# How the accumulated z block in PSUM is handed from the tensor engine to the scalar engine, and the semaphore that reports it

A Trainium2 kernel in raw Bass, reviewed for correctness before it was run.

## The reference

~~~python
import numpy as np
import jax
import jax.numpy as jnp
def _softmax(x, axis=-1):
    return jax.nn.softmax(x, axis=axis)
def _gelu(x):
    return jax.nn.gelu(x, approximate=True)
def _silu(x):
    return jax.nn.silu(x)
def _sigmoid(x):
    return jax.nn.sigmoid(x)
def _layernorm(x, axis=-1, eps=1e-05):
    m = jnp.mean(x, axis=axis, keepdims=True)
    v = jnp.var(x, axis=axis, keepdims=True)
    return (x - m) / jnp.sqrt(v + eps)
def _scatter_add(tgt, idx, src, axis=0):
    return tgt.at[idx].add(src)
def _segment_sum(src, seg, n):
    return jax.ops.segment_sum(src, seg, n)
kernel_name = 'mk_dlrm_tower_d1_rec_r8_2623c5'
def setup_inputs(seed: int=0):
    np.random.seed(seed)
    _w = jnp.asarray
    def _rec_inputs():
        import jax
        import jax.numpy as jnp
        _tk = jax.random.key(seed)
        dense_ctx = jax.random.normal(jax.random.fold_in(_tk, 190), (512, 16), jnp.float32)
        ids = jnp.stack([jax.random.randint(jax.random.fold_in(_tk, 200 + f), (512,), 0, v, jnp.int32) for f, v in enumerate([125000, 12500, 1000, 1000, 1000, 125000, 1250, 12500, 1250, 12500, 12500, 125000, 1000, 12500, 1250, 12500, 1250, 1000, 1250, 1250, 1250, 1250, 1250, 1250, 1000, 1250, 12500, 1000, 1000, 1000, 1250, 1250, 1000, 1000, 1000, 1000, 1000, 1000, 1250, 1250])], axis=1)
        tbl_0 = 0.05 * jax.random.normal(jax.random.fold_in(_tk, 500 + 0), (125000, 64), jnp.float32)
        tbl_1 = 0.05 * jax.random.normal(jax.random.fold_in(_tk, 500 + 1), (12500, 64), jnp.float32)
        tbl_2 = 0.05 * jax.random.normal(jax.random.fold_in(_tk, 500 + 2), (1000, 64), jnp.float32)
        tbl_3 = 0.05 * jax.random.normal(jax.random.fold_in(_tk, 500 + 3), (1000, 64), jnp.float32)
        tbl_4 = 0.05 * jax.random.normal(jax.random.fold_in(_tk, 500 + 4), (1000, 64), jnp.float32)
        tbl_5 = 0.05 * jax.random.normal(jax.random.fold_in(_tk, 500 + 5), (125000, 64), jnp.float32)
        tbl_6 = 0.05 * jax.random.normal(jax.random.fold_in(_tk, 500 + 6), (1250, 64), jnp.float32)
        tbl_7 = 0.05 * jax.random.normal(jax.random.fold_in(_tk, 500 + 7), (12500, 64), jnp.float32)
        tbl_8 = 0.05 * jax.random.normal(jax.random.fold_in(_tk, 500 + 8), (1250, 64), jnp.float32)
        tbl_9 = 0.05 * jax.random.normal(jax.random.fold_in(_tk, 500 + 9), (12500, 64), jnp.float32)
        tbl_10 = 0.05 * jax.random.normal(jax.random.fold_in(_tk, 500 + 10), (12500, 64), jnp.float32)
        tbl_11 = 0.05 * jax.random.normal(jax.random.fold_in(_tk, 500 + 11), (125000, 64), jnp.float32)
        tbl_12 = 0.05 * jax.random.normal(jax.random.fold_in(_tk, 500 + 12), (1000, 64), jnp.float32)
        tbl_13 = 0.05 * jax.random.normal(jax.random.fold_in(_tk, 500 + 13), (12500, 64), jnp.float32)
        tbl_14 = 0.05 * jax.random.normal(jax.random.fold_in(_tk, 500 + 14), (1250, 64), jnp.float32)
        tbl_15 = 0.05 * jax.random.normal(jax.random.fold_in(_tk, 500 + 15), (12500, 64), jnp.float32)
        tbl_16 = 0.05 * jax.random.normal(jax.random.fold_in(_tk, 500 + 16), (1250, 64), jnp.float32)
        tbl_17 = 0.05 * jax.random.normal(jax.random.fold_in(_tk, 500 + 17), (1000, 64), jnp.float32)
        tbl_18 = 0.05 * jax.random.normal(jax.random.fold_in(_tk, 500 + 18), (1250, 64), jnp.float32)
        tbl_19 = 0.05 * jax.random.normal(jax.random.fold_in(_tk, 500 + 19), (1250, 64), jnp.float32)
        tbl_20 = 0.05 * jax.random.normal(jax.random.fold_in(_tk, 500 + 20), (1250, 64), jnp.float32)
        tbl_21 = 0.05 * jax.random.normal(jax.random.fold_in(_tk, 500 + 21), (1250, 64), jnp.float32)
        tbl_22 = 0.05 * jax.random.normal(jax.random.fold_in(_tk, 500 + 22), (1250, 64), jnp.float32)
        tbl_23 = 0.05 * jax.random.normal(jax.random.fold_in(_tk, 500 + 23), (1250, 64), jnp.float32)
        tbl_24 = 0.05 * jax.random.normal(jax.random.fold_in(_tk, 500 + 24), (1000, 64), jnp.float32)
        tbl_25 = 0.05 * jax.random.normal(jax.random.fold_in(_tk, 500 + 25), (1250, 64), jnp.float32)
        tbl_26 = 0.05 * jax.random.normal(jax.random.fold_in(_tk, 500 + 26), (12500, 64), jnp.float32)
        tbl_27 = 0.05 * jax.random.normal(jax.random.fold_in(_tk, 500 + 27), (1000, 64), jnp.float32)
        tbl_28 = 0.05 * jax.random.normal(jax.random.fold_in(_tk, 500 + 28), (1000, 64), jnp.float32)
        tbl_29 = 0.05 * jax.random.normal(jax.random.fold_in(_tk, 500 + 29), (1000, 64), jnp.float32)
        tbl_30 = 0.05 * jax.random.normal(jax.random.fold_in(_tk, 500 + 30), (1250, 64), jnp.float32)
        tbl_31 = 0.05 * jax.random.normal(jax.random.fold_in(_tk, 500 + 31), (1250, 64), jnp.float32)
        tbl_32 = 0.05 * jax.random.normal(jax.random.fold_in(_tk, 500 + 32), (1000, 64), jnp.float32)
        tbl_33 = 0.05 * jax.random.normal(jax.random.fold_in(_tk, 500 + 33), (1000, 64), jnp.float32)
        tbl_34 = 0.05 * jax.random.normal(jax.random.fold_in(_tk, 500 + 34), (1000, 64), jnp.float32)
        tbl_35 = 0.05 * jax.random.normal(jax.random.fold_in(_tk, 500 + 35), (1000, 64), jnp.float32)
        tbl_36 = 0.05 * jax.random.normal(jax.random.fold_in(_tk, 500 + 36), (1000, 64), jnp.float32)
        tbl_37 = 0.05 * jax.random.normal(jax.random.fold_in(_tk, 500 + 37), (1000, 64), jnp.float32)
        tbl_38 = 0.05 * jax.random.normal(jax.random.fold_in(_tk, 500 + 38), (1250, 64), jnp.float32)
        tbl_39 = 0.05 * jax.random.normal(jax.random.fold_in(_tk, 500 + 39), (1250, 64), jnp.float32)
        _rk = jax.random.fold_in(_tk, 7)
        W_top1 = 0.0354441 * jax.random.normal(jax.random.fold_in(_tk, 801), (796, 512), jnp.float32)
        W_top2 = 0.0441942 * jax.random.normal(jax.random.fold_in(_tk, 802), (512, 256), jnp.float32)
        W_top3 = 0.0625 * jax.random.normal(jax.random.fold_in(_tk, 803), (256, 1), jnp.float32)
        b_top1 = jnp.zeros((512,), jnp.float32)
        b_top2 = jnp.zeros((256,), jnp.float32)
        return (dense_ctx, ids, tbl_0, tbl_1, tbl_2, tbl_3, tbl_4, tbl_5, tbl_6, tbl_7, tbl_8, tbl_9, tbl_10, tbl_11, tbl_12, tbl_13, tbl_14, tbl_15, tbl_16, tbl_17, tbl_18, tbl_19, tbl_20, tbl_21, tbl_22, tbl_23, tbl_24, tbl_25, tbl_26, tbl_27, tbl_28, tbl_29, tbl_30, tbl_31, tbl_32, tbl_33, tbl_34, tbl_35, tbl_36, tbl_37, tbl_38, tbl_39, W_top1, b_top1, W_top2, b_top2, W_top3)
    dense_ctx, ids, tbl_0, tbl_1, tbl_2, tbl_3, tbl_4, tbl_5, tbl_6, tbl_7, tbl_8, tbl_9, tbl_10, tbl_11, tbl_12, tbl_13, tbl_14, tbl_15, tbl_16, tbl_17, tbl_18, tbl_19, tbl_20, tbl_21, tbl_22, tbl_23, tbl_24, tbl_25, tbl_26, tbl_27, tbl_28, tbl_29, tbl_30, tbl_31, tbl_32, tbl_33, tbl_34, tbl_35, tbl_36, tbl_37, tbl_38, tbl_39, W_top1, b_top1, W_top2, b_top2, W_top3 = _rec_inputs()
    def _L0_rec_setup():
        import jax, jax.numpy as jnp
        import numpy as np
        def _pair_indices(num_fields):
            i_idx, j_idx = np.triu_indices(num_fields, k=1)
            return (jnp.asarray(i_idx), jnp.asarray(j_idx))
        key = jax.random.key(seed)
        k1, k2 = jax.random.split(key)
        B, F, D = (256, 40, 64)
        P = F * (F - 1) // 2
        x = jax.random.normal(k1, (B, F, D), dtype=jnp.float32)
        W = jax.random.normal(k2, (P, D, D), dtype=jnp.float32) * (1.0 / np.sqrt(D))
        return {'x': x, 'W': W}
    _L0_rec_all = _L0_rec_setup()
    _L0_rec_in = {k: v for k, v in _L0_rec_all.items() if k in ('W',)}
    del _L0_rec_all
    return {'dense_ctx': dense_ctx, 'ids': ids, 'tbl_0': tbl_0, 'tbl_1': tbl_1, 'tbl_2': tbl_2, 'tbl_3': tbl_3, 'tbl_4': tbl_4, 'tbl_5': tbl_5, 'tbl_6': tbl_6, 'tbl_7': tbl_7, 'tbl_8': tbl_8, 'tbl_9': tbl_9, 'tbl_10': tbl_10, 'tbl_11': tbl_11, 'tbl_12': tbl_12, 'tbl_13': tbl_13, 'tbl_14': tbl_14, 'tbl_15': tbl_15, 'tbl_16': tbl_16, 'tbl_17': tbl_17, 'tbl_18': tbl_18, 'tbl_19': tbl_19, 'tbl_20': tbl_20, 'tbl_21': tbl_21, 'tbl_22': tbl_22, 'tbl_23': tbl_23, 'tbl_24': tbl_24, 'tbl_25': tbl_25, 'tbl_26': tbl_26, 'tbl_27': tbl_27, 'tbl_28': tbl_28, 'tbl_29': tbl_29, 'tbl_30': tbl_30, 'tbl_31': tbl_31, 'tbl_32': tbl_32, 'tbl_33': tbl_33, 'tbl_34': tbl_34, 'tbl_35': tbl_35, 'tbl_36': tbl_36, 'tbl_37': tbl_37, 'tbl_38': tbl_38, 'tbl_39': tbl_39, 'W_top1': W_top1, 'b_top1': b_top1, 'W_top2': W_top2, 'b_top2': b_top2, 'W_top3': W_top3, 'L0_rec_W': _L0_rec_in['W']}
def reference(dense_ctx, ids, tbl_0, tbl_1, tbl_2, tbl_3, tbl_4, tbl_5, tbl_6, tbl_7, tbl_8, tbl_9, tbl_10, tbl_11, tbl_12, tbl_13, tbl_14, tbl_15, tbl_16, tbl_17, tbl_18, tbl_19, tbl_20, tbl_21, tbl_22, tbl_23, tbl_24, tbl_25, tbl_26, tbl_27, tbl_28, tbl_29, tbl_30, tbl_31, tbl_32, tbl_33, tbl_34, tbl_35, tbl_36, tbl_37, tbl_38, tbl_39, W_top1, b_top1, W_top2, b_top2, W_top3, L0_rec_W):
    import jax
    import jax.numpy as jnp
    def _L0_rec_ref(x, W):
        import jax, jax.numpy as jnp
        import numpy as np
        def _pair_indices(num_fields):
            i_idx, j_idx = np.triu_indices(num_fields, k=1)
            return (jnp.asarray(i_idx), jnp.asarray(j_idx))
        B, F, D = x.shape
        i_idx, j_idx = _pair_indices(F)
        vi = x[:, i_idx, :]
        vj = x[:, j_idx, :]
        viW = jnp.einsum('bpd,pde->bpe', vi, W)
        out = jnp.einsum('bpe,bpe->bp', viW, vj)
        return out
    e = jnp.stack([tbl_0[ids[:, 0]], tbl_1[ids[:, 1]], tbl_2[ids[:, 2]], tbl_3[ids[:, 3]], tbl_4[ids[:, 4]], tbl_5[ids[:, 5]], tbl_6[ids[:, 6]], tbl_7[ids[:, 7]], tbl_8[ids[:, 8]], tbl_9[ids[:, 9]], tbl_10[ids[:, 10]], tbl_11[ids[:, 11]], tbl_12[ids[:, 12]], tbl_13[ids[:, 13]], tbl_14[ids[:, 14]], tbl_15[ids[:, 15]], tbl_16[ids[:, 16]], tbl_17[ids[:, 17]], tbl_18[ids[:, 18]], tbl_19[ids[:, 19]], tbl_20[ids[:, 20]], tbl_21[ids[:, 21]], tbl_22[ids[:, 22]], tbl_23[ids[:, 23]], tbl_24[ids[:, 24]], tbl_25[ids[:, 25]], tbl_26[ids[:, 26]], tbl_27[ids[:, 27]], tbl_28[ids[:, 28]], tbl_29[ids[:, 29]], tbl_30[ids[:, 30]], tbl_31[ids[:, 31]], tbl_32[ids[:, 32]], tbl_33[ids[:, 33]], tbl_34[ids[:, 34]], tbl_35[ids[:, 35]], tbl_36[ids[:, 36]], tbl_37[ids[:, 37]], tbl_38[ids[:, 38]], tbl_39[ids[:, 39]]], axis=1)
    z = _L0_rec_ref(e, L0_rec_W)
    z = z.reshape(z.shape[0], -1)
    h = jnp.concatenate([z, dense_ctx], axis=1)
    h = jnp.maximum(h @ W_top1 + b_top1, 0.0)
    h = jnp.maximum(h @ W_top2 + b_top2, 0.0)
    y = h @ W_top3
    return y
_drawn_inputs = setup_inputs
def setup_inputs(seed=0):
    import zlib
    import numpy as np
    out = dict(_drawn_inputs(seed))
    spreads = {'b_top1': (0.0, 0.1), 'b_top2': (0.0, 0.1)}
    factors = {}
    for name, (base, spread) in spreads.items():
        noise = np.random.default_rng([zlib.crc32(name.encode()), seed]).standard_normal(out[name].shape)
        drawn = base * np.exp(spread * noise) if base else spread * noise
        out[name] = jnp.asarray(drawn.astype(out[name].dtype))
    for name, factor in factors.items():
        out[name] = (out[name] * factor).astype(out[name].dtype)
    return out
~~~

## The kernel before

This version passed the check below.

~~~python
from contextlib import ExitStack
import concourse.bass as bass
from concourse import mybir
F32 = mybir.dt.float32
F32R = mybir.dt.float32r
I32 = mybir.dt.int32
ALU = mybir.AluOpType
ACT = mybir.ActivationFunctionType
ROWS = 128
BANK = 512
FIELDS = 40
DIM = 64
BATCH = 512
DENSE = 16
BATCH_TILES = BATCH // ROWS
FIELD_PAIRS = FIELDS // 2
PAIRS = FIELDS * (FIELDS - 1) // 2
GROUP_SIZES = [4] * 6 + [8] * 2
ROUND = 4
QUAD = 32
GATHER_SLOTS = 4
RAW_SLOTS = 6
SPLIT_SLOTS = 4
Y_SLOTS = 3
P_SLOTS = 4
def pair_index(i, j):
    return i * FIELDS - i * (i + 1) // 2 + (j - i - 1)
class Plan:
    def __init__(self):
        self.tiles = []
        self.group_start = []
        a = 0
        for size in GROUP_SIZES:
            self.group_start.append(len(self.tiles) // ROUND)
            for i in range(a + size - 1):
                first = max(a, i + 1) // 2 * 2
                self.tiles += [(i, j) for j in range(first, a + size, 2)]
            a += size
        assert a == FIELDS and len(self.tiles) % ROUND == 0
        self.rounds = len(self.tiles) // ROUND
        self.halves = 2 * self.rounds
        self.group_start.append(self.rounds)
        self.rows = []
        block, fill, quad = 0, [0, 0, 0, QUAD], 0
        self.blocks = [[None] * ROWS]
        for q in range(DENSE):
            self.blocks[0][3 * QUAD + q] = PAIRS + q
        for i, j in self.tiles:
            n = 1 if i == j else 2
            free = [(quad + s) % 4 for s in range(4) if fill[(quad + s) % 4] + n <= QUAD]
            if not free:
                block, fill = block + 1, [0] * 4
                self.blocks.append([None] * ROWS)
                free = [quad]
            quad = free[0]
            row = fill[quad]
            self.rows.append((block, quad, row))
            for s in range(n):
                at = j + 1 if n == 1 else j + s
                self.blocks[block][quad * QUAD + row + s] = pair_index(i, at)
            fill[quad] += n
            quad = (quad + 1) % 4
        assert all(fill), "every quadrant of the last block must be written"
        self.block_last_half = [
            max(t for t in range(len(self.tiles)) if self.rows[t][0] == b) // 2 for b in range(len(self.blocks))
        ]
        self.split_round = []
        k = 0
        for g, size in enumerate(GROUP_SIZES):
            before = self.group_start[g] - (self.group_start[g - 1] if g else 0)
            m = size // 2
            for s in range(m):
                lead = 1 + (m - 1 - s) * min(3, before // m)
                self.split_round.append(max(0, self.group_start[g] - lead))
                k += 1
    def weight_runs(self, r):
        runs = []
        for s, (i, j) in enumerate(self.tiles[ROUND * r:ROUND * r + ROUND]):
            for e in range(2):
                p = max(0, pair_index(i, j + 1) - 1 + e)
                slot = 2 * s + e
                if runs and runs[-1][0] + runs[-1][1] == p:
                    runs[-1][1] += 1
                else:
                    runs.append([p, 1, slot])
        return runs
    def ops_of_half(self, h):
        (i0, j0), (i1, j1) = self.tiles[2 * h:2 * h + 2]
        return [(0, 2)] if j1 == j0 + 2 else [(0, 1), (1, 1)]
    def splits_on_pool(self, r):
        return r % 4 == 3 if r < 50 else r % 8 != 7
def dlrm_tower(nc, dense_ctx, ids, tables, W_top1, b_top1, W_top2, b_top2, W_top3, W, identity, selectors,
               w1_rows, out):
    plan = Plan()
    H1 = W_top1.shape[1]
    H2 = W_top2.shape[1]
    M1, M2 = H1 // ROWS, H2 // ROWS
    NBLK = len(plan.blocks)
    with ExitStack() as ctx:
        def sb(name, shape, dt=F32):
            return ctx.enter_context(nc.sbuf_tensor(name, shape, dt))
        def psum(name, shape):
            return ctx.enter_context(nc.psum_tensor(name, shape, F32))
        def sem(name):
            return ctx.enter_context(nc.semaphore(name))
        ids_sb = sb("ids_sb", [ROWS, BATCH_TILES, FIELDS], I32)
        w1_rows_sb = sb("w1_rows_sb", [ROWS, NBLK], I32)
        ident = sb("ident", [ROWS, ROWS])
        select = sb("select", [ROWS, 2, 2 * QUAD])
        dense = sb("dense", [ROWS, BATCH_TILES, QUAD])
        gathered = sb("gathered", [ROWS, GATHER_SLOTS, BATCH_TILES, 2 * DIM])
        x_full = sb("x_full", [ROWS, FIELD_PAIRS, BATCH])
        x_split = sb("x_split", [ROWS, FIELDS, BATCH], F32R)
        w_raw = sb("w_raw", [ROWS, RAW_SLOTS, 2 * ROUND, DIM])
        w_hi = sb("w_hi", [ROWS, SPLIT_SLOTS, ROUND * ROWS], F32R)
        w_lo = sb("w_lo", [ROWS, SPLIT_SLOTS, ROUND * ROWS], F32R)
        prod = sb("prod", [ROWS, P_SLOTS, 2, BATCH])
        zT = sb("zT", [ROWS, NBLK, BATCH])
        w1 = sb("w1", [ROWS, NBLK, H1])
        w2 = sb("w2", [ROWS, M1, H2])
        w3 = sb("w3", [ROWS, M2])
        b1 = sb("b1", [ROWS, M1])
        b2 = sb("b2", [ROWS, M2])
        h1 = x_full[:, 0:M1, :]
        h2 = x_full[:, M1:M1 + M2, :]
        y_row = x_full[0:1, M1 + M2, :]
        y_ps = psum("y_ps", [ROWS, Y_SLOTS, 2, BANK])
        z_ps = psum("z_ps", [ROWS, BANK])
        t_ps = psum("t_ps", [ROWS, BANK])
        h1_ps = [t_ps[:, :], y_ps[:, 0, 0, :], y_ps[:, 0, 1, :], y_ps[:, 1, 0, :]]
        h2_ps = [y_ps[:, 1, 1, :], y_ps[:, 2, 0, :]]
        out_ps = y_ps[0:1, 2, 1, :]
        assert M1 == len(h1_ps) and M2 == len(h2_ps)
        ids_loaded = sem("ids_loaded")
        tables_loaded = sem("tables_loaded")
        head_loaded = sem("head_loaded")
        dense_zeroed = sem("dense_zeroed")
        dense_loaded = sem("dense_loaded")
        w1_rows_loaded = sem("w1_rows_loaded")
        w1_loaded = sem("w1_loaded")
        fields_gathered = [sem(f"fields_gathered{s}") for s in range(GATHER_SLOTS)]
        fields_transposed = sem("fields_transposed")
        x_copied = sem("x_copied")
        x_ready = sem("x_ready")
        raw_loaded = [sem(f"raw_loaded{s}") for s in range(RAW_SLOTS)]
        hi_ready = sem("hi_ready")
        lo_ready_dve = sem("lo_ready_dve")
        lo_ready_pool = sem("lo_ready_pool")
        y_ready = sem("y_ready")
        prod_ready = sem("prod_ready")
        prod_used = sem("prod_used")
        z_summed = sem("z_summed")
        z_saved = sem("z_saved")
        h1_summed = sem("h1_summed")
        h1_ready = sem("h1_ready")
        h2_summed = sem("h2_summed")
        h2_ready = sem("h2_ready")
        out_summed = sem("out_summed")
        out_ready = sem("out_ready")
        out_stored = sem("out_stored")
        raw_count, issued = [], [0] * RAW_SLOTS
        runs = [plan.weight_runs(r) for r in range(plan.rounds)]
        for r in range(plan.rounds):
            issued[r % RAW_SLOTS] += 16 * 2 * len(runs[r])
            raw_count.append(issued[r % RAW_SLOTS])
        pool_rounds = [plan.splits_on_pool(r) for r in range(plan.rounds)]
        def wait_lo(engine, r):
            if pool_rounds[r]:
                engine.wait_ge(lo_ready_pool, sum(pool_rounds[:r + 1]))
            else:
                engine.wait_ge(lo_ready_dve, r + 1 - sum(pool_rounds[:r + 1]))
        def wait_lo_all(engine, r):
            on_pool = sum(pool_rounds[:r + 1])
            if on_pool:
                engine.wait_ge(lo_ready_pool, on_pool)
            if r + 1 - on_pool:
                engine.wait_ge(lo_ready_dve, r + 1 - on_pool)
        WEIGHT_LEAD = SPLIT_SLOTS - 1
        def weights_to_split(r):
            if r == 0:
                return range(min(WEIGHT_LEAD + 1, plan.rounds))
            return [r + WEIGHT_LEAD] if r + WEIGHT_LEAD < plan.rounds else []
        def fields_to_split(r):
            return [k for k in range(FIELD_PAIRS) if plan.split_round[k] == r]
        def split_lo(engine, c):
            slot = c % SPLIT_SLOTS
            return engine.tensor_tensor(
                w_lo[:, slot, :], w_raw[:, c % RAW_SLOTS, :, :].rearrange("p n e -> p (n e)"),
                w_hi[:, slot, :].bitcast(F32), ALU.subtract)
        block = ctx.enter_context(nc.Block())
        @block.sync
        def _(sp):
            sp.dma_start(ids_sb[:, :, :], ids.rearrange("(c p) f -> p c f", p=ROWS)).then_inc(ids_loaded, 16)
            for r in range(plan.rounds):
                slot = r % RAW_SLOTS
                if r >= RAW_SLOTS:
                    wait_lo_all(sp, r - RAW_SLOTS)
                for p, n, at in runs[r]:
                    for half in range(2):
                        sp.dma_start(w_raw[half * DIM:half * DIM + DIM, slot, at:at + n, :],
                                     W[p:p + n, :, :].rearrange("p d e -> d p e")).then_inc(raw_loaded[slot], 16)
            sp.wait_ge(out_ready, 1)
            sp.dma_start(out.rearrange("b o -> o b"), y_row).then_inc(out_stored, 16)
            sp.wait_ge(out_stored, 16)
        @block.gpsimd
        def _(pool):
            def gather_fields(k):
                slot = k % GATHER_SLOTS
                if k >= GATHER_SLOTS:
                    pool.wait_ge(fields_transposed, k - GATHER_SLOTS + 1)
                for f in range(2):
                    for c in range(BATCH_TILES):
                        field = 2 * k + f
                        nc.gpsimd.indirect_dma_start(
                            gathered[:, slot, c, f * DIM:f * DIM + DIM], None, tables[field][:, :],
                            bass.IndirectOffsetOnAxis(ap=ids_sb[:, c, field:field + 1], axis=0),
                        ).then_inc(fields_gathered[slot], 16)
            nc.gpsimd.memset(dense[:, :, :], 0.0).then_inc(dense_zeroed, 1)
            pool.wait_ge(ids_loaded, 16)
            for k in range(GATHER_SLOTS):
                gather_fields(k)
            for r in range(plan.rounds):
                for k in fields_to_split(r):
                    if k + GATHER_SLOTS < FIELD_PAIRS:
                        gather_fields(k + GATHER_SLOTS)
                for c in weights_to_split(r):
                    if pool_rounds[c]:
                        pool.wait_ge(hi_ready, c + 1)
                        split_lo(nc.gpsimd, c).then_inc(lo_ready_pool, 1)
                if r == plan.group_start[-2] + 4:
                    pool.wait_ge(w1_rows_loaded, 16)
                    for b in range(NBLK):
                        nc.gpsimd.indirect_dma_start(
                            w1[:, b, :], None, W_top1[:, :],
                            bass.IndirectOffsetOnAxis(ap=w1_rows_sb[:, b:b + 1], axis=0),
                        ).then_inc(w1_loaded, 16)
        @block.scalar
        def _(act):
            act.dma_start(ident[:, :], identity).then_inc(tables_loaded, 16)
            act.dma_start(select[:, :, :], selectors).then_inc(tables_loaded, 16)
            act.wait_ge(dense_zeroed, 1)
            act.dma_start(dense[:, :, 0:DENSE], dense_ctx.rearrange("(c p) q -> p c q", p=ROWS)).then_inc(
                dense_loaded, 16)
            act.dma_start(w1_rows_sb[:, :], w1_rows).then_inc(w1_rows_loaded, 16)
            act.dma_start(w2[:, :, :], W_top2.rearrange("(k p) n -> p k n", p=ROWS)).then_inc(head_loaded, 16)
            act.dma_start(w3[:, :], W_top3.rearrange("(k p) o -> p (k o)", p=ROWS),
                          allow_slow_non_contiguous=True).then_inc(head_loaded, 16)
            act.dma_start(b1[:, :], b_top1.rearrange("(k p) -> p k", p=ROWS),
                          allow_slow_non_contiguous=True).then_inc(head_loaded, 16)
            act.dma_start(b2[:, :], b_top2.rearrange("(k p) -> p k", p=ROWS),
                          allow_slow_non_contiguous=True).then_inc(head_loaded, 16)
            def save_z(b):
                act.wait_ge(z_summed, b + 1)
                nc.scalar.copy(zT[:, b, :], z_ps[:, :]).then_inc(z_saved, 1)
            saved = 0
            for r in range(plan.rounds):
                for k in fields_to_split(r):
                    act.wait_ge(fields_transposed, k + 1)
                    nc.scalar.copy(x_split[0:DIM, 2 * k, :], t_ps[0:DIM, :])
                    nc.scalar.copy(x_split[DIM:, 2 * k + 1, :], t_ps[DIM:, :])
                    nc.scalar.copy(x_full[:, k, :], t_ps[:, :]).then_inc(x_copied, 1)
                for c in weights_to_split(r):
                    act.wait_ge(raw_loaded[c % RAW_SLOTS], raw_count[c])
                    if c >= SPLIT_SLOTS:
                        act.wait_ge(y_ready, 2 * (c - SPLIT_SLOTS) + 2)
                    nc.scalar.copy(w_hi[:, c % SPLIT_SLOTS, :],
                                   w_raw[:, c % RAW_SLOTS, :, :].rearrange("p n e -> p (n e)")).then_inc(hi_ready, 1)
                while saved < NBLK and plan.block_last_half[saved] < 2 * r:
                    save_z(saved)
                    saved += 1
            while saved < NBLK:
                save_z(saved)
                saved += 1
            act.wait_ge(head_loaded, 64)
            for m in range(M1):
                act.wait_ge(h1_summed, m + 1)
                nc.scalar.activation(h1[:, m, :], h1_ps[m], ACT.Relu, bias=b1[:, m:m + 1]).then_inc(h1_ready, 1)
            for m in range(M2):
                act.wait_ge(h2_summed, m + 1)
                nc.scalar.activation(h2[:, m, :], h2_ps[m], ACT.Relu, bias=b2[:, m:m + 1]).then_inc(h2_ready, 1)
            act.wait_ge(out_summed, 1)
            nc.scalar.copy(y_row, out_ps).then_inc(out_ready, 1)
        @block.vector
        def _(dve):
            def products(h):
                dve.wait_ge(y_ready, h + 1)
                if h >= P_SLOTS:
                    dve.wait_ge(prod_used, h - P_SLOTS + 1)
                for t, n in plan.ops_of_half(h):
                    j = plan.tiles[2 * h + t][1]
                    last = nc.vector.tensor_tensor(
                        prod[:, h % P_SLOTS, t:t + n, :], y_ps[:, h % Y_SLOTS, t:t + n, :],
                        x_full[:, j // 2:j // 2 + n, :], ALU.mult)
                last.then_inc(prod_ready, 1)
            for r in range(plan.rounds):
                for k in fields_to_split(r):
                    dve.wait_ge(x_copied, k + 1)
                    nc.vector.tensor_tensor(x_split[DIM:, 2 * k, :], x_full[0:DIM, k, :],
                                            x_split[0:DIM, 2 * k, :].bitcast(F32), ALU.subtract)
                    nc.vector.tensor_tensor(x_split[0:DIM, 2 * k + 1, :], x_full[DIM:, k, :],
                                            x_split[DIM:, 2 * k + 1, :].bitcast(F32),
                                            ALU.subtract).then_inc(x_ready, 1)
                for c in weights_to_split(r):
                    if not pool_rounds[c]:
                        dve.wait_ge(hi_ready, c + 1)
                        split_lo(nc.vector, c).then_inc(lo_ready_dve, 1)
                products(2 * r)
                products(2 * r + 1)
        @block.tensor
        def _(pe):
            have = {"fields": 0}
            def transpose_fields(k):
                slot = k % GATHER_SLOTS
                pe.wait_ge(fields_gathered[slot], 16 * 2 * BATCH_TILES * (k // GATHER_SLOTS + 1))
                if k:
                    pe.wait_ge(x_copied, k)
                for c in range(BATCH_TILES):
                    last = nc.tensor.transpose(t_ps[:, c * ROWS:(c + 1) * ROWS], gathered[:, slot, c, :], ident[:, :])
                last.then_inc(fields_transposed, 1)
            def interact(h):
                r = h // 2
                if h % 2 == 0:
                    pe.wait_ge(hi_ready, r + 1)
                    wait_lo(pe, r)
                if h >= Y_SLOTS:
                    pe.wait_ge(prod_ready, h - Y_SLOTS + 1)
                for t in range(2):
                    i, j = plan.tiles[2 * h + t]
                    need = max(i, j + 1) // 2 + 1
                    if need > have["fields"]:
                        pe.wait_ge(x_ready, need)
                        have["fields"] = need
                    col = (2 * (h % 2) + t) * ROWS
                    for part, weights in enumerate((w_hi, w_lo)):
                        last = nc.tensor.matmul(y_ps[:, h % Y_SLOTS, t, :], weights[:, r % SPLIT_SLOTS, col:col + ROWS],
                                                x_split[:, i, :], start=(part == 0), stop=(part == 1))
                last.then_inc(y_ready, 1)
            opened = set()
            last_of = {(b, q): max(t for t, at in enumerate(plan.rows) if at[:2] == (b, q))
                       for b, q in {at[:2] for at in plan.rows}}
            def sum_rows(h):
                pe.wait_ge(prod_ready, h + 1)
                for t in range(2):
                    tile = 2 * h + t
                    i, j = plan.tiles[tile]
                    b, q, row = plan.rows[tile]
                    if b and not any((b, s) in opened for s in range(4)):
                        pe.wait_ge(z_saved, b)
                    last = nc.tensor.matmul(
                        z_ps[q * QUAD:(q + 1) * QUAD, :],
                        select[:, int(i == j), QUAD - 1 - row:2 * QUAD - 1 - row],
                        prod[:, h % P_SLOTS, t, :], start=(b, q) not in opened, stop=last_of[b, q] == tile)
                    opened.add((b, q))
                    if tile == max(last_of[b, s] for s in range(4) if (b, s) in last_of):
                        last.then_inc(z_summed, 1)
                last_tile_inc(last, h)
            def last_tile_inc(last, h):
                if plan.block_last_half.count(h):
                    pe.nop().then_inc(prod_used, 1)
                else:
                    last.then_inc(prod_used, 1)
            pe.wait_ge(tables_loaded, 32)
            pe.wait_ge(dense_loaded, 16)
            for c in range(BATCH_TILES):
                nc.tensor.matmul(z_ps[3 * QUAD:, c * ROWS:(c + 1) * ROWS], dense[:, c, :], ident[:, :],
                                 start=True, stop=True)
            opened.add((0, 3))
            for r in range(plan.rounds):
                for k in fields_to_split(r):
                    transpose_fields(k)
                interact(2 * r)
                interact(2 * r + 1)
                if r:
                    sum_rows(2 * r - 2)
                    sum_rows(2 * r - 1)
            def layer1(m, blocks):
                for b in blocks:
                    last = nc.tensor.matmul(h1_ps[m], w1[:, b, m * ROWS:(m + 1) * ROWS], zT[:, b, :],
                                            start=(b == 0), stop=(b == NBLK - 1))
                return last
            pe.wait_ge(w1_loaded, 16 * NBLK)
            pe.wait_ge(z_saved, NBLK - 1)
            layer1(0, range(NBLK - 1))
            sum_rows(plan.halves - 2)
            sum_rows(plan.halves - 1)
            for m in range(1, M1):
                layer1(m, range(NBLK - 1))
            pe.wait_ge(z_saved, NBLK)
            for m in range(M1):
                layer1(m, [NBLK - 1]).then_inc(h1_summed, 1)
            pe.wait_ge(head_loaded, 64)
            for m in range(M2):
                for k in range(M1):
                    if m == 0:
                        pe.wait_ge(h1_ready, k + 1)
                    last = nc.tensor.matmul(h2_ps[m], w2[:, k, m * ROWS:(m + 1) * ROWS], h1[:, k, :],
                                            start=(k == 0), stop=(k == M1 - 1))
                last.then_inc(h2_summed, 1)
            for k in range(M2):
                pe.wait_ge(h2_ready, k + 1)
                last = nc.tensor.matmul(out_ps, w3[:, k:k + 1], h2[:, k, :], start=(k == 0), stop=(k == M2 - 1))
            last.then_inc(out_summed, 1)
def kernel(**inputs):
    import numpy as np
    import concourse.bacc as bacc
    from concourse.bass_utils import run_bass_kernel_spmd
    plan = Plan()
    identity = np.eye(ROWS, dtype=np.float32)
    selectors = np.zeros((ROWS, 2, 2 * QUAD), np.float32)
    selectors[:DIM, 0, QUAD - 1] = 1.0
    selectors[DIM:, 0, QUAD] = 1.0
    selectors[DIM:, 1, QUAD - 1] = 1.0
    w1_rows = np.array([[b[p] or 0 for b in plan.blocks] for p in range(ROWS)], np.int32)
    nc = bacc.Bacc("TRN2", target_bir_lowering=False, num_devices=1)
    arrays = {}
    def given(name, array):
        array = np.ascontiguousarray(array)
        arrays[name] = array
        return nc.dram_tensor(name, array.shape, mybir.dt.from_np(array.dtype), kind="ExternalInput").ap()
    of = {name: given(f"in_{name}", a) for name, a in inputs.items()}
    tables = [of[f"tbl_{f}"] for f in range(FIELDS)]
    out = nc.dram_tensor("out_0", (BATCH, 1), F32, kind="ExternalOutput").ap()
    dlrm_tower(nc, of["dense_ctx"], of["ids"], tables, of["W_top1"], of["b_top1"], of["W_top2"], of["b_top2"],
               of["W_top3"], of["L0_rec_W"], given("identity", identity), given("selectors", selectors),
               given("w1_rows", w1_rows), out)
    r = run_bass_kernel_spmd(nc, [arrays], core_ids=[0])
    return r.results[0]["out_0"]
~~~

## The change

The change drops the dedicated `z_summed` semaphore and lets the scalar engine learn that a z block is complete from `prod_used`, which the tensor engine already raises once per half. `save_z(b)` waits for the half that holds the block's last tile, given by `plan.block_last_half[b] + 1`. Since no matmul then needs two increments, the `pe.nop()` fallback and `last_tile_inc` go away, and every increment of `prod_used` sits on a real matmul.

~~~diff
--- before.py
+++ after.py
@@ -148,9 +148,8 @@
         lo_ready_pool = sem("lo_ready_pool")
         y_ready = sem("y_ready")
         prod_ready = sem("prod_ready")
         prod_used = sem("prod_used")
-        z_summed = sem("z_summed")
         z_saved = sem("z_saved")
         h1_summed = sem("h1_summed")
         h1_ready = sem("h1_ready")
         h2_summed = sem("h2_summed")
@@ -249,9 +248,9 @@
                           allow_slow_non_contiguous=True).then_inc(head_loaded, 16)
             act.dma_start(b2[:, :], b_top2.rearrange("(k p) -> p k", p=ROWS),
                           allow_slow_non_contiguous=True).then_inc(head_loaded, 16)
             def save_z(b):
-                act.wait_ge(z_summed, b + 1)
+                act.wait_ge(prod_used, plan.block_last_half[b] + 1)
                 nc.scalar.copy(zT[:, b, :], z_ps[:, :]).then_inc(z_saved, 1)
             saved = 0
             for r in range(plan.rounds):
                 for k in fields_to_split(r):
@@ -350,16 +349,9 @@
                         z_ps[q * QUAD:(q + 1) * QUAD, :],
                         select[:, int(i == j), QUAD - 1 - row:2 * QUAD - 1 - row],
                         prod[:, h % P_SLOTS, t, :], start=(b, q) not in opened, stop=last_of[b, q] == tile)
                     opened.add((b, q))
-                    if tile == max(last_of[b, s] for s in range(4) if (b, s) in last_of):
-                        last.then_inc(z_summed, 1)
-                last_tile_inc(last, h)
-            def last_tile_inc(last, h):
-                if plan.block_last_half.count(h):
-                    pe.nop().then_inc(prod_used, 1)
-                else:
-                    last.then_inc(prod_used, 1)
+                last.then_inc(prod_used, 1)
             pe.wait_ge(tables_loaded, 32)
             pe.wait_ge(dense_loaded, 16)
             for c in range(BATCH_TILES):
                 nc.tensor.matmul(z_ps[3 * QUAD:, c * ROWS:(c + 1) * ROWS], dense[:, c, :], ident[:, :],
~~~

## The check

The check is the build for the chip, then a run in the instruction-level simulator with its race detector on. The run must end, and the outputs must be finite and agree with the reference within bounds. The ways it can end:

A. it passes
B. a data race: two accesses to the same memory (SBUF, PSUM or DRAM) that nothing orders, a PSUM bank conflict among them
C. a semaphore race: a wait that different increments can meet, or an increment or clear that is not ordered with a wait and can change what the wait sees
D. deadlock or hang: instructions wait on each other for ever, whether the build finds the cycle, the simulator stops, or the run times out
E. NaN or inf turns up in an output or on the way
F. wrong values: finite, but they differ from the reference by more than the check allows
G. a read of memory that was never written or still holds another tile's data, or an access out of bounds
H. the build refuses the kernel: no space, an operand or instruction that the hardware rules do not allow, or a check of the builder such as low-precision accumulation
I. the chip stops the program with an error

## The review, before the run

**z_ps, the riskiest buffer.** TensorE writes it in `sum_rows`, and ScalarE reads it in `save_z`. Two orders are needed:
- The copy must follow the block's last matmul. This is now `act.wait_ge(prod_used, plan.block_last_half[b] + 1)`.
- The next block's first matmul must follow the copy. This is `pe.wait_ge(z_saved, b)`, inside the `for t in range(2)` loop.

The old increment of `z_summed` sat on the block's last tile, even when that was t=0 of a half. The new signal comes only after both tiles of the half. So it matters whether a block ever ends on t=0.

**Packing with numbers.** A group of four starting at a gives 2a tiles with n=2, then n = 1,2,2,1.
- The groups cover tiles 0–3, 4–15, 16–35 and 36–63.
- The one-row tiles among the first 60 are 0, 3, 12, 15, 32 and 35.
- Block 0 starts with `fill` [0,0,0,32], so tile t goes to quadrant t mod 3.
- Tiles 0, 3, 12 and 15 fall in quadrant 0; tiles 32 and 35 fall in quadrant 2.
- After tile 47 the fill is [28,32,30,32].
- Tile 48 goes to quadrant 0 (30), tile 49 to quadrant 2 (32), tile 50 to quadrant 0 (32).
- Tile 51 finds no room and opens block 1.

As a check, 51 tiles hold 102 − 6 = 96 rows, exactly the three free quadrants. So `block_last_half[0]` is 50 // 2 = 25, and half 25 holds tile 50 (block 0) and tile 51 (block 1).

**Trace at round 13.** PE runs `interact(26)`, `interact(27)`, `sum_rows(24)`, then `sum_rows(25)`.
- Halves 0 to 24 have raised `prod_used` to 25.
- In `sum_rows(25)`, t=0 issues tile 50.
- At t=1, b is 1 and no (1, s) is in `opened`, so PE stops at `pe.wait_ge(z_saved, 1)`.
- Only `save_z(0)` raises `z_saved`. ACT reaches it in round 13 (25 < 26) and waits for `prod_used` ≥ 26.
- The 26th increment is on the t=1 matmul, behind PE's wait.

Each engine waits for the other. DVE then starves on `y_ready`. The SP and Pool streams stall behind them.

Nothing else can release the cycle. `prod_used` has no other producer, and PE executes its stream in order. The same split recurs at tiles 116/117, where block 1's 66 tiles end on t=0 of half 58.

**Reaching that point.**
- `products(25)` needs `prod_used` ≥ 22 and `y_ready` ≥ 26, both met.
- `interact(27)` needs `prod_ready` ≥ 25, met.
- ACT's round-13 weight copy (c=16) needs `y_ready` ≥ 26, met.
- Any field copies of round 13 come before `save_z` in ACT's stream, so PE's transposes are served.

**Other points, found safe.**
- Slot reuse in `prod`: DVE waits for `prod_used` ≥ h − 3. The increment is now on the half's last matmul, stronger than the former nop, which signals dispatch and not completion.
- A half's final matmul completes after the earlier ones, so a met count would prove the block complete. The copy itself would be ordered.
- Semaphore counts: `prod_used` rises by one per half, 200 in all. Its waits are monotone thresholds from one producer.
- Build: each matmul now carries at most one increment. No use of `z_summed` remains.
- PSUM banks, shapes, dtypes, row selectors and arithmetic are unchanged from the passing version.

**Least trusted place:** the pair `act.wait_ge(prod_used, plan.block_last_half[b] + 1)` and `pe.wait_ge(z_saved, b)` when a block begins at t=1.

Chances: A 2%, B 1%, C 1%, D 94%, E 0.5%, F 0.5%, G 0.5%, H 0.4%, I 0.1%.

Forecast: D

## The result

The version deadlocked.

~~~text
DeadlockException: Deadlock detected!
simulate(): machine quiescent with 11 timeline(s) still parked — deadlock:
  core 0 I-1268: parked on SemWait { wait: SyncWait { sync_type: semaphore, id: 125, ant_name: Some("prod_used"), wait_mode: sem_ge_imm, wait_value: Some(26), wait_reg: None }, receive_overhead_ns: 8 }
  core 0 I-1270: parked on DeviceAcquire { device: Engine { engine: Activation, component: WAIT_STAGE }, role: OTHER, parts: DeviceParts { mask: 65535, mode: 0 } }
  core 0 I-1728: parked on SemWait { wait: SyncWait { sync_type: semaphore, id: 120, ant_name: Some("hi_ready"), wait_mode: sem_ge_imm, wait_value: Some(18), wait_reg: None }, receive_overhead_ns: 7 }
  core 0 I-1730: parked on DeviceAcquire { device: Engine { engine: DVE, component: WAIT_STAGE }, role: OTHER, parts: DeviceParts { mask: 65535, mode: 0 } }
  core 0 I-188: parked on SemWait { wait: SyncWait { sync_type: semaphore, id: 121, ant_name: Some("lo_ready_dve"), wait_mode: sem_ge_imm, wait_value: Some(14), wait_reg: None }, receive_overhead_ns: 0 }
  core 0 I-2657: parked on DeviceAcquire { device: Engine { engine: PE, component: WAIT_STAGE }, role: OTHER, parts: DeviceParts { mask: 65535, mode: 0 } }
  core 0 I-2657: parked on SemWait { wait: SyncWait { sync_type: semaphore, id: 126, ant_name: Some("z_saved"), wait_mode: sem_ge_imm, wait_value: Some(1), wait_reg: None }, receive_overhead_ns: 29 }
  core 0 I-2660: parked on DeviceAcquire { device: Engine { engine: PE, component: WAIT_STAGE }, role: OTHER, parts: DeviceParts { mask: 65535, mode: 0 } }
  core 0 I-874: parked on SemWait { wait: SyncWait { sync_type: semaphore, id: 111, ant_name: Some("fields_transposed"), wait_mode: sem_ge_imm, wait_value: Some(10), wait_reg: None }, receive_overhead_ns: 8 }
  Core 0: PE waits for ACT, ACT waits for PE.
  Core 0: PE is stuck at I-2657 (Matmult, kernel.py:348): z_saved (Sem126) is 0 and must be >= 1. ACT I-1268 (TensorCopy, kernel.py:253) would add 1, but ACT is stuck at it; 6 more instructions would add to it.
  Core 0: ACT is stuck at I-1268 (TensorCopy, kernel.py:253): prod_used (Sem125) is 25 and must be >= 26. PE I-2657 (Matmult, kernel.py:348) would add 1, but PE is stuck at it; 174 more instructions would add to it.
  Core 0: DVE is stuck at I-1728 (TensorTensor, kernel.py:186): hi_ready (Sem120) is 17 and must be >= 18. ACT I-1271 (TensorCopy, kernel.py:265) would add 1, but comes 2 instructions after I-1268, where ACT is stuck; 82 more instructions would add to it.
[cut]
~~~

## The repair

A later version passed the same check. Against the failing version:

~~~diff
--- before.py
+++ after.py
@@ -45,10 +45,10 @@
         self.blocks = [[None] * ROWS]
         for q in range(DENSE):
             self.blocks[0][3 * QUAD + q] = PAIRS + q
-        for i, j in self.tiles:
+        for t, (i, j) in enumerate(self.tiles):
             n = 1 if i == j else 2
             free = [(quad + s) % 4 for s in range(4) if fill[(quad + s) % 4] + n <= QUAD]
-            if not free:
+            if t % 2 == 0 and sum((QUAD - f) // 2 for f in fill) < 2:
                 block, fill = block + 1, [0] * 4
                 self.blocks.append([None] * ROWS)
                 free = [quad]
~~~

## Why

**The fault.** A block of `z_ps` can end on the first tile of a half, with the next block beginning on the second tile of that half. The changed hand-over reports a block only at the end of a half.

**Where that happens.** In `Plan`, the packing puts tiles 0 to 50 in block 0. Their 102 − 6 = 96 rows fill the three quadrants that `fill = [0, 0, 0, QUAD]` leaves free. Tile 51 finds `if not free:` true and opens block 1. Tile 51 is t=1 of half 25, and `block_last_half[0]` is 50 // 2 = 25.

**The two waits in code order.**
- TensorE, `sum_rows(25)`: at t=0 it issues tile 50. At t=1 it meets `pe.wait_ge(z_saved, b)` with b = 1, then the matmul of tile 51. Only on that matmul does `last.then_inc(prod_used, 1)` raise the count from 25 to 26.
- ScalarE, round 13 (25 < 26): it meets `act.wait_ge(prod_used, plan.block_last_half[b] + 1)`, which asks for 26. The copy behind that wait makes the first increment of `z_saved`.

On each engine the wait comes before the increment the other needs. PE waits for ACT's copy, and ACT waits for PE's tile-51 matmul. Each engine issues its own stream in order, so neither moves.

**The message agrees.** PE's I-2657 needs `z_saved` ≥ 1 and would itself add to `prod_used`. ACT's I-1268 needs `prod_used` ≥ 26, finds 25, and would itself add to `z_saved`. The totals fit too: 25 + 1 + 174 = 200 halves, and 1 + 6 = 7 blocks.

The other parked engines follow from this pair. DVE's `hi_ready` ≥ 18 is for c = 17, whose copy ACT reaches in round 14, after the stuck `save_z(0)`. SP's `lo_ready_dve` ≥ 14 is for that same c = 17, the fourteenth round not split on Pool. Pool's `fields_transposed` ≥ 10 waits for field pair 9, which PE transposes in round 15.

**Why the earlier version ran.** Its `z_summed` increment sat on the block's own last matmul, tile 50, ahead of PE's wait. ACT could copy while PE stood at tile 51.

**The repair.** The working line is `if t % 2 == 0 and sum((QUAD - f) // 2 for f in fill) < 2:`.
- `t % 2 == 0` lets a block begin only on the first tile of a half. The previous block's last half is then an earlier half, and its increment lies ahead of `pe.wait_ge(z_saved, b)` in PE's stream.
- The sum counts free two-row places. At least two must remain, so both tiles of the half fit. The even tile uses at most one, so the odd tile always finds a quadrant.

At tile 50 the fill is [30, 32, 32, 32], which leaves one place. Block 1 therefore opens at tile 50, and `block_last_half[0]` becomes 24. ACT waits for 25, which half 24 supplies before PE reaches its own wait.

`for t, (i, j) in enumerate(self.tiles):` only supplies `t`. The synchronisation lines stay exactly as in the failing version, so this removes the cycle and does not hide it from the check. The two rows left empty in block 0 are harmless by the code: the 32-wide selector slice writes zeros there, and `b[p] or 0` gathers a real row of `W_top1` for them.

**Not settled.** Counted by hand, the failing packing splits again at tiles 116 and 117. The run stopped at the first split, so that one is not run.

## On a chip

Yes, the same cycle would hang a chip: the code makes each engine's wait precede the increment the other needs, and the Trainium skill's "TensorE: Matmul & The Clock Gate" says matmuls stay in program order, so tile 51's matmul cannot be passed. The skill's "Debugging Trainium Hangs" names an unsatisfiable set of semaphore waits as a cause of a hang, which there ends in an execution timeout. This is not run on a chip.

## The review in hindsight

The forecast of D was right, and the report shows the predicted pair with the predicted values: `z_saved` 0 against 1 and `prod_used` 25 against 26. What decided it was working the packing through to a real tile instead of reasoning about blocks in general. "Tile 51 finds no room and opens block 1" puts the boundary inside half 25, and from there the order of the wait and the increment in `sum_rows` gives the cycle.

One side claim was wrong: "DVE then starves on `y_ready`". The tool shows DVE at `hi_ready`, 17 against 18. `interact(26)` and `interact(27)` precede `sum_rows(25)` in PE's stream, so `products(26)` and `products(27)` can run. DVE then enters round 14, where `dve.wait_ge(hi_ready, c + 1)` for c = 17 stands before `products(28)`. Reading the body of DVE's round loop in order would have shown it. The claim concerns only an engine stalled by the cycle, so the verdict did not depend on it.

## What to carry to other kernels

When a dedicated semaphore is replaced by one that already exists, compare the points where the two are raised, because a coarser signal may come after a wait that the finer one preceded. For each wait of the producer on the consumer, check that the increment the consumer needs lies earlier in the producer's own stream. Where the boundary depends on computed packing, work it out to the actual item: here block 0 ended on the first tile of half 25. Here, aligning the boundary with the unit that raises the signal removed the cycle without another semaphore.
